# A change to a kernel

A Trainium2 kernel in raw Bass. Each change is traced through the code before it is run; then its result is given, and at the end why.

## The inputs

The reference program's inputs, by name, type and shape:

~~~text
x: float32 [50000, 128]
src: int32 [25000]
dst: int32 [25000]
edge_attr_128: float32 [25000, 128]
edge_type_8: int32 [25000]
edge_weight: float32 [25000]
L0_gnn_w1a: float32 [128, 64]
L0_gnn_b1a: float32 [64]
L0_gnn_w1b: float32 [64, 64]
L0_gnn_b1b: float32 [64]
L0_gnn_w2a: float32 [64, 256]
L0_gnn_b2a: float32 [256]
L0_gnn_w2b: float32 [256, 256]
L0_gnn_b2b: float32 [256]
L0_gnn_wl: float32 [256, 128]
L0_gnn_bl: float32 [128]
L1_gnn_bases: float32 [4, 128, 128]
L1_gnn_w_comp: float32 [8, 4]
L2_gnn_W: float32 [128, 128]
L2_gnn_bias: float32 [128]
L3_gnn_W: float32 [3, 128, 128]
L3_gnn_att_src: float32 [3, 128]
L3_gnn_att_dst: float32 [3, 128]
L3_gnn_W_e: float32 [3, 128, 128]
L3_gnn_att_edge: float32 [3, 128]
L3_gnn_bias: float32 [3, 128]
L3_gnn_ln_gamma: float32 [3, 128]
L3_gnn_ln_beta: float32 [3, 128]
~~~

## The kernel

This version passes the check below. Parts that the changes do not touch are left out, as marked.

~~~python
from contextlib import ExitStack
import numpy as np
import concourse.bass as bass
from concourse import mybir
F32 = mybir.dt.float32
I32 = mybir.dt.int32
BF16 = mybir.dt.bfloat16
ALU = mybir.AluOpType
ACT = mybir.ActivationFunctionType
AXX = mybir.AxisListType.X
N = 50000
E = 25000
D = 128
H = 64
CE = 127
G4 = 4
ROWP = 100
CHUNKS = 2 * ROWP
AG = CHUNKS // G4
SLOTS = 128 * CHUNKS
GN = 128 * G4
# ... lines 22 to 33 stand in the diff
PLAN = BATCHES, (96, 190, 290), 2.6, 2.6
LAST_PLAN = LAST_BATCHES, (280,), 3.4, 5.0
def gat_plan(batches, ready, node_time, sum_time):
    n, a = list(range(DG + 4)), list(range(AG + 6))
    pieces = [(b, part) for b in range(len(batches)) for part in range(9 if b else 8)]
    own = [(None, part) for part in range(4)]
# ... lines 40 to 66 left out
def live(k, u, lag, count):
    return not isinstance(k, int) or 0 <= UN * k + u - lag < count
# ... lines 69 to 73 left out
        self.eng, self.sem, self.per, self.j = eng, sem, per, per
# ... lines 75 to 89 left out
class Net:
# ... lines 91 to 93 left out
    def scope(self, phase):
        ctx = ExitStack()
        nc = self.nc
        def sb(name, shape, dt=F32):
            return ctx.enter_context(nc.sbuf_tensor(f"{phase}_{name}", shape, dt))
        def ps(name, shape=(128, 512)):
            return ctx.enter_context(nc.psum_tensor(f"{phase}_{name}", list(shape), F32))
        sems = []
        def sem(name):
            sems.append(nc.alloc_semaphore(name=f"{phase}_{name}"))
            return sems[-1]
# ... lines 105 to 108 left out
        return ctx, sb, ps, sem
    def part(self, name):
        mem = ExitStack()
        nc = self.nc
        def sb(n, shape, dt=F32):
            return mem.enter_context(nc.sbuf_tensor(f"{name}_{n}", shape, dt))
        def ps(n, shape=(128, 512)):
            return mem.enter_context(nc.psum_tensor(f"{name}_{n}", list(shape), F32))
        return mem, sb, ps
    def allocate(self, ctx):
# ... lines 119 to 124 stand in the diff
            return nc.dram_tensor(name, (rows, width), dt, kind="Internal").ap()
        self.ident = sb("ident", [128, 128])
        self.msgs = sb("msgs", [128, CHUNKS, XW])
        self.own_i = sb("own_i", [128, CHUNKS], I32)
        self.row_i = sb("row_i", [128, CHUNKS], I32)
        self.deg = sb("deg", [128, CHUNKS, 4])
        self.att_s = sb("att_s", [128, CHUNKS, 3])
        self.w_edge = sb("w_edge", [128, CHUNKS])
        self.w_self = sb("w_self", [128, CHUNKS])
# ... lines 134 to 145 left out
        self.t2 = dram("t_h1", SLOTS + NPAD, H)
        self.t3 = dram("t_x1", SLOTS + NPAD, D)
        self.t4 = dram("t_x2", SLOTS + 128, D)
        self.th = [dram(f"t_gat{l}", SLOTS + NPAD, XW) for l in range(3)]
        self.x3 = dram("t_x3", SLOTS + NPAD, D)
# ... lines 151 to 162 stand in the diff
        self.row4_i = sb("row4_i", [128, CHUNKS], I32)
        self.zero_id = sb("zero_id", [128, CHUNKS], I32)
        self.put_i = sb("put_i", [128, CHUNKS], I32)
        self.ty = sb("ty", [128, CHUNKS]); self.wcol = sb("wcol", [128, CHUNKS]); self.wcomp = sb("wcomp", [128, 8, 4])
        self.coef = sb("coef", [128, 4, CHUNKS])
        self.et_c = sb("et_c", [128, CHUNKS, 3])
        self.dis = sb("dis", [128, CHUNKS])
        self.far = sb("far", [ROWP, 256])
        self.iota = sb("iota", [128, 128])
# ... lines 172 to 175 left out
        self.bc = sb("bc", [128, D])
# ... lines 177 to 184 left out
        for sem, value in waits:
# ... lines 186 to 189 left out
    def nodes(self, t, k, u, lag=0, base=SLOTS):
        v = t[base:base + NPAD, :].rearrange("(g p j) f -> g p j f", p=128, j=G4)
        return v[bass.ds(UN * k + u - lag, 1), :, :, :].rearrange("g p j f -> p (g j) f")
    def weights_parts(self, sb, ps, sem):
# ... lines 194 to 197 left out
        we = sb("we", [D, 3, D]); prod = sb("prod", [D, 3, 3, D]); wraw = sb("wraw", [D, 3, D])
        bl = sb("bl", [128, 3, D]); begin = sb("begin", [1, 1]); gcol = sb("gcol", [D, 3]); mean = sb("mean", [128, 3, 3]); bcol = sb("bcol", [D, 2]); spread = sb("spread", [D, 4, D])
        ones = sb("ones", [128, 128])
# ... lines 201 to 206 stand in the diff
        cols = lambda v: v.rearrange("(t p) -> p t", p=128)
        loads = [
# ... lines 209 to 226 left out
            (self.bet[:], row(a["L3_gnn_ln_beta"][2, :])),
        ]
        def load(act):
# ... lines 230 to 241 stand in the diff
            nc.gpsimd.memset(spread[:, 3, :], 0.0).then_inc(zeroed, 1)
            nc.gpsimd.memset(begin[:], 0.0).then_inc(self.begun, 1)
            pool.wait_ge(ready, 3)
            nc.gpsimd.affine_select(out=self.ident[:], in_=self.ident[:], compare_op=ALU.not_equal,
                                    fill=1.0, base=0, pattern=[[-1, 128]],
                                    channel_multiplier=1).then_inc(ready, 1)
            nc.gpsimd.iota(self.iota[:], pattern=[[1, 128]], base=0, channel_multiplier=0,
                           allow_small_or_imprecise_dtypes=True).then_inc(ready, 1)
        def fold(dve):
# ... lines 251 to 253 left out
            dve.wait_ge(ready, 5)
# ... lines 255 to 260 left out
            nc.vector.tensor_reduce(self.wx[:, :, D], prod[:, 0], AXX, ALU.add).then_inc(folded, 1)
            nc.vector.tensor_reduce(self.wx[:, :, D + 2], prod[:, 1], AXX, ALU.add).then_inc(folded, 1)
# ... lines 263 to 269 stand in the diff
            nc.vector.tensor_reduce(mean2[:, 0:1], p_x[:, 3 * D:4 * D], AXX, ALU.add).then_inc(even, 1)
            nc.vector.tensor_reduce(mean2[:, 1:2], self.bg[:], AXX, ALU.add).then_inc(even, 1)
# ... lines 272 to 275 left out
            nc.vector.tensor_scalar(self.wg[:], p_x[:, 3 * D:4 * D], mean2[:, 0:1], None, ALU.subtract).then_inc(kept, 1)
# ... lines 277 to 279 left out
            nc.vector.tensor_scalar(self.wgam[:], self.ident[:], -1.0 / D, gcol[:, 2:3], ALU.add, ALU.mult).then_inc(kept, 1)
            dve.wait_ge(made, 1)
            nc.vector.tensor_copy(self.wc[:].rearrange("p a b -> p (a b)"), p_w[:, 0:2 * D]).then_inc(kept, 1)
            nc.vector.tensor_tensor(self.bc[:], p_w[:, 2 * D:3 * D], self.bc[:], ALU.add).then_inc(kept, 1)
# ... lines 284 to 303 left out
            nc.vector.tensor_copy(self.cxt[:], p_x[:, 0:3 * D].rearrange("p (l f) -> p l f", l=3)[:, :, 0]).then_inc(kept, 1)
        def turn(pe):
            pe.wait_ge(loaded, 16 * len(loads))
            pe.wait_ge(ready, 5)
# ... lines 308 to 311 left out
            nc.tensor.transpose(p_x[:, 3 * D:4 * D], wgr[:], self.ident[:]).then_inc(turned, 1)
# ... lines 313 to 318 left out
            for k in range(2):
                nc.tensor.matmul(p_w[:, 2 * D:3 * D], spread[:, k, :], wl[:, k, :], start=(k == 0), stop=(k == 1))
            for l in (1, 2):
                last = nc.tensor.matmul(p_c[:, (l - 1) * XW:l * XW], spread[:, 1 + l, :], self.wx[:, l, :],
                                        start=True, stop=True)
            last.then_inc(made, 1)
            pe.wait_ge(centred, 1)
# ... lines 326 to 332 stand in the diff
        rest = E - whole * RE
        dst_raw = sb("dst_raw", [ROWP, RE + 2], I32)
        raw = sb("raw", [ROWP, 2, RE], I32)
        wr = sb("wr", [ROWP, RE])
        dstf = sb("dstf", [ROWP, RE + 2])
# ... lines 338 to 344 stand in the diff
        loaded, cleared, told, v, turned, rows_done, gone = (
            sem("loaded"), sem("cleared"), sem("told"), sem("v"), sem("turned"), sem("rows_done"), sem("gone"))
        halves = lambda x: x.rearrange("p (j k) -> p j k", j=2)
        dst_loads = [
            (dst_raw[0:1, 1:RE + 2], bass.AP(tensor=a["dst"].tensor, offset=0, ap=[[RE, 1], [1, RE + 1]])),
            (dst_raw[1:whole, :], bass.AP(tensor=a["dst"].tensor, offset=RE - 1, ap=[[RE, whole - 1], [1, RE + 2]])),
            (dst_raw[whole:whole + 1, 0:rest + 1],
             bass.AP(tensor=a["dst"].tensor, offset=whole * RE - 1, ap=[[RE, 1], [1, rest + 1]])),
        ]
        other_loads = []
        for t, name in ((raw[:, 0], "src"), (raw[:, 1], "edge_type_8"), (wr[:], "edge_weight")):
# ... lines 356 to 376 stand in the diff
            sp.wait_ge(loaded, 16 * n_loads)
        def clear(pool):
            nc.gpsimd.memset(dst_raw[:], FAR).then_inc(cleared, 1)
            nc.gpsimd.memset(raw[:].rearrange("p a b -> p (a b)"), 0).then_inc(cleared, 1)
            nc.gpsimd.memset(wr[:], 0.0).then_inc(cleared, 1)
            nc.gpsimd.memset(row[:].rearrange("p a b -> p (a b)"), 0.0).then_inc(cleared, 1)
# ... lines 383 to 394 stand in the diff
            nc.gpsimd.memset(self.startneg[:], 0.0).then_inc(told, 1)
        def find(dve):
            count = [0]
            def after(ins):
                count[0] += 1
                ins.then_inc(v, 1)
# ... lines 401 to 421 stand in the diff
            dve.wait_ge(v, count[0])
            nc.vector.tensor_scalar(self.notend[:], self.end[:], -1.0, 1.0, ALU.mult, ALU.add).then_inc(v, 1)
            nc.vector.tensor_scalar(self.startneg[:], start[:], -BIG, None, ALU.mult).then_inc(v, 1)
            nc.vector.tensor_scalar(halves(row[:, 2])[:, :, 1:128], cur, float(-FAR), None, ALU.add).then_inc(v, 1)
# ... lines 426 to 428 left out
            after(nc.vector.tensor_tensor(row[:, 2], row[:, 2], self.end[:], ALU.mult))
# ... lines 430 to 445 left out
            nc.vector.tensor_copy(goes16[:], self.goes[:]).then_inc(flagged, 1)
            after(nc.vector.tensor_scalar(self.pre[:], self.preneg[:], -1.0, None, ALU.is_gt))
# ... lines 448 to 454 stand in the diff
            nc.vector.tensor_copy(both(self.q[:]), of(5)).then_inc(v, 1)
            nc.vector.tensor_copy(self.flag_rows[:].rearrange("o a b -> o (a b)"), p[6][0:1, 0:2 * ROWP]).then_inc(v, 1)
# ... lines 457 to 492 stand in the diff
            @block.gpsimd
            def _(pool):
                g_clear, g_tell, g_first = g_fill
                g_clear(pool)
                w_fill(pool)
# ... lines 498 to 500 left out
            def _(dve):
                g_find(dve)
# ... lines 503 to 511 stand in the diff
        u = i % UN
        wait(pool, freeing, i - UN + 1)
        for j in range(G4):
            self.nc.gpsimd.indirect_dma_start(
                out=ring[:, u, j, 0:width], out_offset=None, in_=table,
                in_offset=bass.IndirectOffsetOnAxis(ap=idx[:, i * G4 + j:i * G4 + j + 1], axis=0)).then_inc(arrived[u], 16)
    def resident_gather(self, idx, table, width, arrived, chunks=range(CHUNKS), **bound):
        for c in chunks:
# ... lines 520 to 561 stand in the diff
            for j in range(G4):
                last = nc.vector.bn_stats(out=st[:, j, :], in_=rows(j))
# ... lines 564 to 578 left out
    def norm_apply(self, out, rows, rs, nb, tiles=range(G4)):
# ... lines 580 to 583 left out
    def each(self, row):
        return row.rearrange("p (o f) -> p o f", o=1).to_broadcast([128, G4, row.shape[1]])
    def dense_part(self, block, sem, pool_program):
        nc, a = self.nc, self.a
        mem, sb, ps = self.part("de")
        with mem:
# ... lines 590 to 598 left out
            p_x, p_a, p_b, p_o = (ps(n) for n in ("p_x", "p_a", "p_b", "p_o"))
            p_c = ps("p_c", (128, 2, 512))
            p_h = ps("p_h", (128, 2, 512))
            arrived = [sem(f"arrived{u}") for u in range(UN)]
# ... lines 603 to 610 left out
            def _(sp):
                sp.wait_ge(s["cleared"], 1)
                def step(k, u):
                    i = UN * k + u
                    if live(k, u, 0, DG):
                        wait(sp, s["dve_r"], i - UN + 1)
                        if isinstance(i, int) and i == DG - 1:
                            sp.dma_start(x[0:last_rows, u], a["x"][(DG - 1) * GN:N, :].rearrange("(p j) f -> p j f", j=G4)).then_inc(arrived[u], 16)
                        else:
                            t = a["x"][0:(DG - 1) * GN, :].rearrange("(g p j) f -> g p j f", p=128, j=G4)
                            sp.dma_start(x[:, u], t[bass.ds(i, 1)].rearrange("g p j f -> p (g j) f")).then_inc(arrived[u], 16)
                    for lag, done, table, rows, sems in ((2, "dve_h1", self.t2, h1, out2), (5, "act_x1", self.t3, x1, out3),
                                                         (7, "act_x3", self.x3, x3, outx), (9, "dve_h0", self.th[0], h0, outh)):
                        if live(k, u, lag, DG):
                            w = (u - lag) % 2
                            sp.wait_ge(s[done], i - lag + 1)
                            sp.dma_start(self.nodes(table, k, u, lag), rows[:, w]).then_inc(sems[w], 16)
# ... lines 628 to 635 left out
            def _(pe):
                def step(k, u):
                    i = UN * k + u
                    def folded(tiles):
                        if live(k, u, 2, DG):
                            if tiles[0] == 0:
                                pe.wait_ge(s["act_c"], i - 1)
                                wait(pe, s["dve_r"], i - 2)
# ... lines 644 to 659 left out
                        nc.tensor.matmul(p_b[:, 0:256], self.w1b2[:], ha[:], start=True, stop=True).then_inc(s["pe_b"], 1)
# ... lines 661 to 744 left out
            def _(dve):
                link1 = Chain(dve, s["link1"], 7)
                link2 = Chain(dve, s["link2"], 3)
                def step(k, u):
# ... lines 749 to 775 left out
                    if live(k, u, 3, DG):
# ... lines 777 to 779 left out
                        nc.vector.tensor_tensor(r[:, w3 % 2].rearrange("p a b -> p (a b)"), p_o[:],
                                                x[:, w3].rearrange("p a b -> p (a b)"), ALU.add).then_inc(s["dve_r"], 1)
                    rows_out(0)
                    if live(k, u, 3, DG):
                        dve.wait_ge(s["dve_r"], i - 2)
# ... lines 785 to 826 left out
    def sum_chunk(self, pe, n, j, out, m, msg, carried, summed):
        wait(pe, carried, n * G4 + j)
        self.nc.tensor.matmul(out, m[:, j, :], msg, start=True, stop=True).then_inc(summed, 1)
# ... lines 830 to 835 left out
    def stored(self, eng, sems, k, u, lag):
# ... lines 837 to 846 left out
    def stored_rows(self, eng, sem, times):
        wait(eng, sem, 16 * G4 * times)
    def all_stored(self, eng, sems, count):
        for w, sem in enumerate(sems):
            eng.wait_ge(sem, 16 * ((count + len(sems) - 1 - w) // len(sems)))
    def hidden(self, g):
        t = self.msgs[0:H].rearrange("p (g c) f -> p g (c f)", c=G4)
# ... lines 854 to 860 stand in the diff
        tail = E - (AG - 1) * G4 * CE
        assert 0 < tail < CE
        with mem:
            fl = sb("fl", [128, UN, GN], BF16)
            at = sb("at", [D, 2, GN]); rt = sb("rt", [D, 2, GN]); ha = sb("ha", [H, GN]);
            xb = sb("xb", [128, 2, G4, D])
            h1 = sb("h1", [128, 2, G4, H])
            rows = sb("rows", [128, UN + 1, G4, D]); tr = sb("tr", [D, 2, GN])
            pick = sb("pick", [128, 8, CHUNKS])
            p_t = ps("p_t", (128, 2, 512)); p_x, p_e, p_r, p_a, p_b, p_h = (
                ps(n) for n in ("p_x", "p_e", "p_r", "p_a", "p_b", "p_h"))
# ... lines 872 to 882 stand in the diff
                def step(k, u):
                    i = UN * k + u
                    if live(k, u, 0, AG):
                        wait(sp, s["dve_s"], i - UN + 1)
                        f = self.flags[bass.ds(i * GN, GN)].rearrange("(o n) -> o n", o=1).to_broadcast([128, GN])
                        sp.dma_start(fl[:, u], f).then_inc(arrivedf[u], 16)
                        wait(sp, s["pe_e"], i - UN + 1)
# ... lines 890 to 896 left out
                        else:
                            v = bass.AP(tensor=attr.tensor, offset=(G4 * CE - 1) * D,
                                        ap=[[G4 * CE * D, AG - 2], [D, 128], [CE * D, G4], [1, D]])
                            sp.dma_start(rows[:, u], v[bass.ds(i - 1, 1)].rearrange("g p j f -> p (g j) f")).then_inc(arrivede[u], 16)
                    if live(k, u, 3, AG):
                        w = (u - 3) % 2
                        sp.wait_ge(s["dve_b"], i - 2)
                        sp.dma_start(self.slots(self.xd, k, u, 3), xb[:, w]).then_inc(outb[w], 16)
# ... lines 905 to 909 left out
                self.all_stored(sp, out2, AG)
                self.all_stored(sp, outb, AG)
# ... lines 912 to 936 stand in the diff
                            pe.wait_ge(s["last_e"], 16)
                            g = UN
                        else:
                            if isinstance(i, int) and i == 1:
                                pe.wait_ge(s["first_e"], 16)
                            pe.wait_ge(arrivede[v], times)
# ... lines 943 to 945 left out
                        t.then_inc(s["pe_e"], 1)
                    if live(k, u, 4, AG):
                        pe.wait_ge(s["act_a"], i - 3)
                        wait(pe, s["act_b"], i - 4)
                        nc.tensor.matmul(p_b[0:H, :], self.w1b[:], ha[:], start=True, stop=True).then_inc(s["pe_b"], 1)
                    if live(k, u, 2, AG):
                        pe.wait_ge(s["act_e"], i - 1)
                        wait(pe, s["dve_e"], i - 2)
                        for j in range(G4):
                            t = nc.tensor.matmul(p_r[:, 3 * j:3 * j + 3], tr[:, u % 2, j * D:(j + 1) * D], self.ve[:], start=True, stop=True)
                        t.then_inc(s["pe_r"], 1)
                    if live(k, u, 5, AG):
                        pe.wait_ge(s["act_b"], i - 4)
# ... lines 959 to 961 left out
                        t.then_inc(s["pe_h"], 1)
# ... lines 963 to 965 left out
            def _(act):
                def step(k, u):
                    i = UN * k + u
                    if live(k, u, 1, AG):
                        act.wait_ge(s["pe_e"], i)
                        wait(act, s["pe_r"], i - 2)
                        nc.scalar.activation(tr[:, (u - 1) % 2], p_e[:], ACT.Copy).then_inc(s["act_e"], 1)
                    if live(k, u, 3, AG):
                        act.wait_ge(s["pe_a"], i - 2)
                        wait(act, s["pe_b"], i - 3)
# ... lines 976 to 981 stand in the diff
            def _(dve):
                count = [0]
                def after(ins):
                    count[0] += 1
                    ins.then_inc(s["mix"], 1)
                    dve.wait_ge(s["mix"], count[0])
# ... lines 988 to 991 left out
                for r in range(8):
                    nc.vector.tensor_scalar(pick[:, r], self.ty[:], float(r), None, ALU.is_equal).then_inc(s["mix"], 1)
# ... lines 994 to 1001 left out
                def step(k, u):
                    i = UN * k + u
                    if live(k, u, 2, AG):
                        dve.wait_ge(s["pe_x"], i - 1)
                        dve.wait_ge(s["dve_s"], i - 1)
                        wait(dve, s["pe_a"], i - 3)
                        nc.vector.tensor_tensor(rt[:, u % 2], p_x[:], at[:, u % 2], ALU.add).then_inc(s["dve_r"], 1)
                    if live(k, u, 1, AG):
                        v, w = (u - 1) % UN, (u - 1) % 2
                        dve.wait_ge(s["pe_t"], i)
                        dve.wait_ge(arrivedf[v], 16 * (k + (0 if u < 1 else 1)))
                        wait(dve, s["dve_r"], i - 2)
                        if isinstance(i, int) and i == 1:
                            first = 0.0
                        else:
                            self.hold(dve, (s["dve_s"], i - 1))
# ... lines 1018 to 1026 stand in the diff
                                              p_r[:, 0:3 * G4].rearrange("p (c l) -> p c l", l=3)).then_inc(s["dve_e"], 1)
                    if live(k, u, 5, AG):
                        w = (u - 5) % 2
                        dve.wait_ge(s["pe_h"], i - 4)
# ... lines 1031 to 1050 stand in the diff
        with ctx:
            ring = sb("ring", [128, UN, G4, H]); xd = sb("xd", [128, UN, G4, D]); fl = sb("fl", [128, UN, GN], BF16)
            at = sb("at", [H, 2, GN]); rt = sb("rt", [H, 2, GN])
# ... lines 1054 to 1056 left out
            p_t = ps("p_t", (128, 2, 512))
            p_c0, p_c1 = (ps(n) for n in ("p_c0", "p_c1")); p_o = ps("p_o", (128, 2, 512))
# ... lines 1059 to 1079 left out
            def _(sp):
                def step(k, u):
                    i = UN * k + u
                    if live(k, u, 0, AG):
                        wait(sp, s["dve_s"], i - UN + 1)
                        f = self.flags[bass.ds(i * GN, GN)].rearrange("(o n) -> o n", o=1).to_broadcast([128, GN])
                        sp.dma_start(fl[:, u], f).then_inc(arrivedf[u], 16)
                    if live(k, u, 3, AG):
                        w = (u - 3) % UN
                        wait(sp, s["dve_y"], i - 3 - UN + 1)
                        sp.dma_start(xd[:, w], self.slots(self.xd, k, u, 3)).then_inc(arrivedx[w], 16)
# ... lines 1091 to 1188 left out
            def _(dve):
                link = Chain(dve, s["link"], 3)
                count = [0]
                def after(ins):
                    count[0] += 1
                    ins.then_inc(mix, 1)
                    dve.wait_ge(mix, count[0])
                def terms(part):
# ... lines 1197 to 1225 left out
                    if part == 3:
# ... lines 1227 to 1233 left out
                        deg = self.deg[:, :, 0]
# ... lines 1235 to 1271 left out
                        nc.vector.tensor_tensor_scan(at[:, w], fl[0:H, f], p_t[0:H, w], start, ALU.mult, ALU.add).then_inc(s["dve_s"], 1)
# ... lines 1273 to 1275 left out
                        nc.vector.tensor_tensor(rt[:, u % 2], self.hidden(i - 2), at[:, u % 2], ALU.add).then_inc(s["dve_r"], 1)
# ... lines 1277 to 1289 left out
    def phase_rgcn(self):
        nc = self.nc
        ctx, sb, ps, sem = self.scope("rg")
        with ctx:
            ring = sb("ring", [128, UN, G4, D]); x1 = sb("x1", [128, UN, G4, D])
# ... lines 1295 to 1298 left out
            p_t = ps("p_t"); p_b = [ps(f"p_b{j}") for j in range(G4)]; p_s = [ps(f"p_s{w}") for w in range(2)]
            garr = [sem(f"garr{u}") for u in range(UN)]
            arrived = [sem(f"arrived{u}") for u in range(UN)]
# ... lines 1302 to 1497 left out
    def gat_rows_out(self, rows, p_h, inv=None, half=(0, 1)):
# ... lines 1499 to 1505 left out
    def gat_att(self, rows, p_h, group, half=(0, 1)):
# ... lines 1507 to 1510 left out
    def phase_gcn(self):
        nc = self.nc
        ctx, sb, ps, sem = self.scope("gc")
        with ctx:
            ring = sb("ring", [128, UN, G4, D]); x2 = sb("x2", [128, UN, G4, D]); fl = sb("fl", [128, UN, GN], BF16)
# ... lines 1516 to 1518 left out
            p_t = ps("p_t", (128, 2, 512)); p_g = ps("p_g", (128, 2, 512)); p_x = ps("p_x"); p_h = ps("p_h", (128, 2, 512))
            garr = [sem(f"garr{u}") for u in range(UN)]
            arrived = [sem(f"arrived{u}") for u in range(UN)]
# ... lines 1522 to 1624 left out
                        nc.vector.tensor_tensor(x2[:, w], x2[:, w], self.each(self.bg[:]), ALU.add).then_inc(s["dve_b"], 1)
# ... lines 1626 to 1645 left out
                        nc.vector.tensor_tensor_scan(at[:, w], fl[:, f], p_t[:, w], start, ALU.mult, ALU.add).then_inc(s["dve_s"], 1)
# ... lines 1647 to 1657 left out
    def phase_gat(self, layer):
# ... lines 1659 to 1663 left out
        ctx, sb, ps, sem = self.scope(f"t{layer}")
        with ctx:
# ... lines 1666 to 1670 left out
            own = sb("own", [128, CHUNKS]); fill = sb("fill", [ROWP, 256]); base = sb("base", [ROWP, 256])
# ... lines 1672 to 1682 left out
            got = [sem(f"got{b}") for b in range(len(batches))]
# ... lines 1684 to 1701 left out
            halves = lambda x: x.rearrange("q (p j) -> q j p", j=2)
            msg = lambda c: self.msgs[:, c, 0:D]
# ... lines 1704 to 1744 left out
            def _(sp):
                def nodes(i):
# ... lines 1747 to 1753 left out
                def load(g):
# ... lines 1755 to 1766 left out
                def residual(k):
                    kind, g = items[k]
# ... lines 1769 to 1773 left out
                def result(k):
                    kind, g = items[k]
# ... lines 1776 to 1810 left out
            def _(pe):
                def nodes(i):
# ... lines 1813 to 1924 left out
            def _(act):
                bias = self.cxt[:, layer:layer + 1]
                def nodes(i):
# ... lines 1928 to 2002 left out
            def _(dve):
                count = [0]
                def after(ins):
                    count[0] += 1
                    ins.then_inc(v, 1)
                    dve.wait_ge(v, count[0])
# ... lines 2009 to 2029 left out
                def nodes(i):
# ... lines 2031 to 2125 left out
                def weights(b, part):
# ... lines 2127 to 2129 left out
                    turned = 3 + 6 * b
# ... lines 2131 to 2255 left out
~~~

## The check

Each version is built for the chip and then run in the instruction-level simulator with its race detector on. The run must end, and the outputs must be finite and agree with the reference within bounds. A version can fail by a data race, a semaphore race, a deadlock, NaN or inf, wrong values, a read of memory that it has not written, or a refusal by the build. The simulator fills memory that was never written with NaN and refuses most reads of bytes that still belong to an earlier tile. The race detector takes semaphore waits and drains, with what follows from them, as order. Queue order serves between TensorE's matmuls and transposes, except in the row-tile case below; on another engine it does not order a compute instruction's write after an earlier compute instruction's read, whatever the distance. It also counts as data races, when nothing orders them, two engines on one PSUM bank and 32-partition quadrant, reads included; two matmuls from different row tiles of one tiling mode into one bank and quadrant; and two Pool instructions in which different Q7 cores both read or both write the same 16 partitions, the cores being counted from each operand's start partition. A wait on an engine's compute instruction covers its earlier compute instructions. Most reads of SBUF or PSUM bytes last written under another tensor's name are refused, padding included.

## Change 1, to the kernel above

~~~diff
--- before.py
+++ after.py
@@ -22,12 +22,16 @@
 DG = -(-N // GN)
 NPAD = DG * GN
 XW = D + 4
+MW = D + 1
+COPIES = 16
+FILLS = 7
 RE = 2 * CE
 EPS = 1e-5
 FAR = 1 << 17
 BIG = 1e30
 UN = 4
 FIRST = 24
+LATE = 8
 XR = 10
 BATCHES = ((0, 32), (32, 64), (64, ROWP))
 LAST_BATCHES = ((0, ROWP),)
@@ -119,6 +123,8 @@
         nc = self.nc
         self.begun = ctx.enter_context(nc.semaphore("begun"))
         self.got = ctx.enter_context(nc.semaphore("got"))
+        self.x_copied = ctx.enter_context(nc.semaphore("x_copied"))
+        self.map_filled = ctx.enter_context(nc.semaphore("map_filled"))
         def sb(name, shape, dt=F32):
             return ctx.enter_context(nc.sbuf_tensor(name, shape, dt))
         def dram(name, rows, width, dt=F32):
@@ -151,12 +157,16 @@
         self.xd = dram("t_xd", SLOTS, D)
         self.x2 = dram("t_x2s", SLOTS, D)
         self.flags = nc.dram_tensor("t_flags", (SLOTS,), BF16, kind="Internal").ap()
-        self.where = dram("t_where", NPAD + SLOTS, 1, I32)
+        xw = nc.dram_tensor("t_xw", (NPAD * MW + SLOTS,), F32, kind="Internal").ap()
+        self.places = xw.rearrange("(r o) -> r o", o=1)
+        self.xw = xw[0:NPAD * MW].rearrange("(r w) -> r w", w=MW)
+        self.unplaced = xw[NPAD * MW:NPAD * MW + SLOTS].rearrange("(p c) -> p c", p=128)
     def allocate_early(self, ctx):
         nc = self.nc
         def sb(name, shape, dt=F32):
             return ctx.enter_context(nc.sbuf_tensor(name, shape, dt))
-        self.slot_id = sb("slot_id", [128, CHUNKS], I32)
+        self.slot_id = sb("slot_id", [128, CHUNKS])
+        self.node_row = self.deg[:].rearrange("p c o -> p (c o)")[:, 0:NPAD // 128]
         self.q = sb("q", [128, CHUNKS])
         self.src_i = sb("src_i", [128, CHUNKS], I32)
         self.dst_i = sb("dst_i", [128, CHUNKS], I32)
@@ -201,6 +211,7 @@
         p_t = ps("p_t"); p_w = ps("p_w"); p_c = ps("p_c"); p_x = ps("p_x"); mean2 = sb("mean2", [128, 6]); even = sem("even")
         loaded, ready, folded, turned, kept, made = (
             sem("w_loaded"), sem("ready"), sem("folded"), sem("w_turned"), sem("kept"), sem("made"))
+        self.nodes_told = sem("nodes_told")
         zeroed, stored, centred, columns = sem("zeroed"), sem("stored"), sem("centred"), sem("columns")
         row = lambda v: v.rearrange("(o n) -> o n", o=1).to_broadcast([128, v.shape[0]])
         rows3 = lambda v: v.rearrange("(o l) n -> o l n", o=1).to_broadcast([128, 3, D])
@@ -230,12 +241,26 @@
             with nc.allow_non_contiguous_dma(reason="columns of biases, once"):
                 for dst, src in loads:
                     act.dma_start(dst, src).then_inc(loaded, 16)
+                act.wait_ge(self.nodes_told, 1)
+                t = NPAD // 128
+                rows = self.xw[0:NPAD, D:MW].rearrange("(p t) o -> p (t o)", p=128)
+                for n in range(FILLS):
+                    part = slice(n * t // FILLS, (n + 1) * t // FILLS)
+                    act.dma_start(rows[:, part], self.node_row[:, part]).then_inc(self.map_filled, 16)
+                for n in range(COPIES):
+                    part = slice(n * N // COPIES, (n + 1) * N // COPIES)
+                    act.dma_start(self.xw[part, 0:D], a["x"][part, :]).then_inc(self.x_copied, 16)
         def store(sp):
             sp.wait_ge(zeroed, 1)
             sp.dma_start(self.t4[SLOTS:SLOTS + 128, :], spread[:, 3, :]).then_inc(stored, 16)
+            for n in range(N, NPAD, 128):
+                m = min(NPAD, n + 128)
+                sp.dma_start(self.xw[n:m, 0:D], spread[0:m - n, 3, :]).then_inc(stored, 16)
             sp.wait_ge(loaded, 16 * len(loads))
-            sp.wait_ge(stored, 16)
+            sp.wait_ge(stored, 48)
         def fill(pool):
+            nc.gpsimd.iota(self.node_row, pattern=[[1, NPAD // 128]], base=SLOTS, channel_multiplier=NPAD // 128,
+                           allow_small_or_imprecise_dtypes=True).then_inc(self.nodes_told, 1)
             nc.gpsimd.memset(self.ident[:], 0.0).then_inc(ready, 1)
             nc.gpsimd.memset(ones[:], 1.0).then_inc(ready, 1)
             nc.gpsimd.memset(self.eps[:], EPS).then_inc(ready, 1)
@@ -263,7 +288,7 @@
             nc.vector.tensor_reduce(self.ve[:], prod[:, 2], AXX, ALU.add).then_inc(folded, 1)
             for n, c in enumerate((b2b[:, 0:1], b2b[:, 1:2], bcol[:, 0:1], bcol[:, 1:2])):
                 if n == 3:
-                    dve.wait_ge(stored, 16)
+                    dve.wait_ge(stored, 48)
                 nc.vector.tensor_scalar(spread[:, n], ones[:], c, None, ALU.mult).then_inc(folded, 1)
             dve.wait_ge(turned, 1)
             nc.vector.tensor_copy(w2bt[:].rearrange("p a b -> p (a b)"), p_t[:]).then_inc(kept, 1)
@@ -326,7 +351,7 @@
             for l in range(3):
                 last = nc.tensor.transpose(p_x[:, l * D:(l + 1) * D], self.cx[:, l, 0:D], self.ident[:])
             last.then_inc(columns, 1)
-        return load, store, fill, fold, turn, stored, ready
+        return load, store, fill, fold, turn, ready
     def segments_parts(self, sb, ps, sem):
         nc, a = self.nc, self.a
         whole = E // RE
@@ -338,7 +363,7 @@
         row = sb("row", [ROWP, 6, 256])
         start = sb("start", [ROWP, 256]); pos = sb("pos", [ROWP, 256]); tmp = sb("tmp", [ROWP, 256])
         ty, wcol, wcomp = self.ty, self.wcol, self.wcomp
-        deg_tmp = sb("nodes", [128, NPAD // 128], I32)
+        far_row = sb("far_row", [128, CHUNKS], I32)
         far = self.far; goes16 = sb("goes16", [ROWP, 256], BF16); flagged = sem("flagged")
         banks = [ps(f"p{i}") for i in range(4)]
         p = [banks[n // 2][:, (n % 2) * 256:(n % 2) * 256 + 256] for n in range(7)]
@@ -356,21 +381,18 @@
             other_loads.append((t[0:whole, :], a[name][0:whole * RE].rearrange("(p k) -> p k", k=RE)))
             other_loads.append((t[whole:whole + 1, 0:rest],
                                 a[name][whole * RE:E].rearrange("(o k) -> o k", o=1)))
-        src_loads = other_loads[:2]
-        del other_loads[:2]
-        src_loaded, src_row, src_turned, src_ready = (sem(n) for n in ("src_loaded", "src_row", "src_turned", "src_ready"))
-        n_loads = len(dst_loads) + len(other_loads) + 1
+        dst_loaded, dst_row, dst_turned, dst_ready = (sem(n) for n in ("dst_loaded", "dst_row", "dst_turned", "dst_ready"))
+        n_loads = len(other_loads) + 1
         def load(sp):
             sp.wait_ge(cleared, 4)
-            for dst, src in src_loads:
-                sp.dma_start(dst, src).then_inc(src_loaded, 16)
-            for dst, src in dst_loads + other_loads:
+            for dst, src in dst_loads:
+                sp.dma_start(dst, src).then_inc(dst_loaded, 16)
+            for dst, src in other_loads:
                 sp.dma_start(dst, src).then_inc(loaded, 16)
             sp.dma_start(wcomp[:], a["L1_gnn_w_comp"].rearrange("(o r) b -> o r b", o=1).to_broadcast([128, 8, 4])).then_inc(loaded, 16)
-        def store(sp, zeroes):
-            sp.wait_ge(told, 2)
-            sp.dma_start(self.where[0:NPAD].rearrange("(p t) o -> p (t o)", p=128), deg_tmp[:]).then_inc(gone, 16)
-            sp.wait_ge(zeroes, 16)
+        def store(sp):
+            sp.wait_ge(told, 7)
+            sp.dma_start(self.unplaced, self.slot_id[:]).then_inc(gone, 16)
             sp.wait_ge(flagged, 1)
             sp.dma_start(self.flags.rearrange("(p k) -> p k", p=ROWP), goes16[:]).then_inc(gone, 16)
             sp.wait_ge(gone, 32)
@@ -383,12 +405,10 @@
         def tell(pool):
             nc.gpsimd.iota(halves(pos[:]), pattern=[[0, 2], [1, 128]], base=0, channel_multiplier=0,
                            allow_small_or_imprecise_dtypes=True).then_inc(told, 1)
-            nc.gpsimd.iota(deg_tmp[:], pattern=[[1, NPAD // 128]], base=SLOTS,
-                           channel_multiplier=NPAD // 128).then_inc(told, 1)
             nc.gpsimd.iota(self.slot_id[:], pattern=[[1, CHUNKS]], base=0,
-                           channel_multiplier=CHUNKS).then_inc(told, 1)
+                           channel_multiplier=CHUNKS, allow_small_or_imprecise_dtypes=True).then_inc(told, 1)
             nc.gpsimd.iota(self.zero_id[:], pattern=[[0, CHUNKS]], base=SLOTS, channel_multiplier=1).then_inc(told, 1)
-            nc.gpsimd.iota(self.put_i[:], pattern=[[1, CHUNKS]], base=NPAD,
+            nc.gpsimd.iota(self.put_i[:], pattern=[[1, CHUNKS]], base=NPAD * MW,
                            channel_multiplier=CHUNKS).then_inc(told, 1)
             nc.gpsimd.memset(self.end[:], 0.0).then_inc(told, 1)
             nc.gpsimd.memset(start[:], 0.0).then_inc(told, 1)
@@ -401,21 +421,20 @@
                 dve.wait_ge(v, count[0])
             both = lambda t: t.rearrange("q (p j) -> q j p", j=2)
             of = lambda n: p[n][:, 0:CHUNKS].rearrange("q (j p) -> q j p", j=2)
-            dve.wait_ge(src_loaded, 32)
+            dve.wait_ge(dst_loaded, 16 * len(dst_loads))
             dve.wait_ge(cleared, 4)
-            nc.vector.tensor_copy(halves(row[:, 0])[:, :, 1:128], halves(raw[:, 0])).then_inc(src_row, 1)
-            dve.wait_ge(src_turned, 1)
-            after(nc.vector.tensor_copy(both(self.src_i[:]), of(0)))
-            nc.vector.memset(self.src_i[0:1, :], 0).then_inc(src_ready, 1)
+            after(nc.vector.tensor_copy(dstf[:], dst_raw[:]))
+            cur = halves(dstf[:, 1:RE + 1])
+            nc.vector.tensor_scalar(halves(row[:, 1])[:, :, 1:128], cur, float(N - 1), None, ALU.min).then_inc(dst_row, 1)
+            dve.wait_ge(dst_turned, 1)
+            nc.vector.tensor_copy(both(self.dst_i[:]), of(1)).then_inc(dst_ready, 1)
             dve.wait_ge(loaded, 16 * n_loads)
-            dve.wait_ge(told, 8)
-            after(nc.vector.tensor_copy(dstf[:], dst_raw[:]))
+            dve.wait_ge(told, 7)
             after(nc.vector.memset(dstf[0:1, 0:1], -1.0))
-            cur = halves(dstf[:, 1:RE + 1])
             at = lambda t: halves(t[:])[:, :, 1:128]
             nc.vector.tensor_tensor(at(start), cur, halves(dstf[:, 0:RE]), ALU.not_equal).then_inc(v, 1)
             nc.vector.tensor_tensor(at(self.end), cur, halves(dstf[:, 2:RE + 2]), ALU.not_equal).then_inc(v, 1)
-            nc.vector.tensor_scalar(halves(row[:, 1])[:, :, 1:128], cur, float(N - 1), None, ALU.min).then_inc(v, 1)
+            nc.vector.tensor_copy(halves(row[:, 0])[:, :, 1:128], halves(raw[:, 0])).then_inc(v, 1)
             nc.vector.tensor_copy(halves(row[:, 3])[:, :, 1:128], halves(wr[:])).then_inc(v, 1)
             nc.vector.tensor_copy(halves(row[:, 4])[:, :, 1:128], halves(raw[:, 1])).then_inc(v, 1)
             count[0] += 5
@@ -448,7 +467,7 @@
             after(nc.vector.memset(halves(far[:])[:, :, 0], -BIG))
             after(nc.vector.tensor_scalar(halves(far[:])[:, :, 1:128], cur, float(FAR), -BIG, ALU.is_ge, ALU.mult))
             dve.wait_ge(turned, 1)
-            nc.vector.tensor_copy(both(self.dst_i[:]), of(1)).then_inc(v, 1)
+            nc.vector.tensor_copy(both(self.src_i[:]), of(0)).then_inc(v, 1)
             nc.vector.tensor_copy(both(self.own_i[:]), of(2)).then_inc(v, 1)
             nc.vector.tensor_copy(both(wcol[:]), of(3)).then_inc(v, 1)
             nc.vector.tensor_copy(both(ty[:]), of(4)).then_inc(v, 1)
@@ -457,36 +476,38 @@
             count[0] += 6
             dve.wait_ge(v, count[0])
             after(nc.vector.tensor_scalar(self.flag_goes[:], self.flag_rows[:, 0, :], -1.0, None, ALU.is_gt))
-            after(nc.vector.tensor_tensor(self.put_i[:], self.own_i[:], self.put_i[:], ALU.min))
-        def turn_src(pe):
-            pe.wait_ge(src_row, 1)
+            after(nc.vector.memset(self.src_i[0:1, :], N))
+            after(nc.vector.tensor_scalar(far_row[:], self.own_i[:], float(MW), float(D), ALU.mult, ALU.add))
+            after(nc.vector.tensor_tensor(self.put_i[:], far_row[:], self.put_i[:], ALU.min))
+        def turn_dst(pe):
+            pe.wait_ge(dst_row, 1)
             for j in range(2):
-                t = nc.tensor.transpose(p[0][:, j * ROWP:(j + 1) * ROWP], row[:, 0, j * 128:(j + 1) * 128], self.ident[0:ROWP, 0:ROWP])
-            t.then_inc(src_turned, 1)
+                t = nc.tensor.transpose(p[1][:, j * ROWP:(j + 1) * ROWP], row[:, 1, j * 128:(j + 1) * 128], self.ident[0:ROWP, 0:ROWP])
+            t.then_inc(dst_turned, 1)
         def gather_first(pool):
-            pool.wait_ge(src_ready, 1)
-            self.resident_gather(self.src_i, a["x"], D, self.got, range(FIRST))
+            pool.wait_ge(dst_ready, 1)
+            self.resident_gather(self.dst_i, a["x"], D, self.got, range(FIRST))
         def turn(pe):
             pe.wait_ge(rows_done, 1)
             idp = self.ident[0:ROWP, 0:ROWP]
-            for n in range(1, 6):
+            for n in (0, 2, 3, 4, 5):
                 for j in range(2):
                     nc.tensor.transpose(p[n][:, j * ROWP:(j + 1) * ROWP], row[:, n, j * 128:(j + 1) * 128], idp)
             nc.tensor.transpose(p[6][0:1, 0:ROWP], self.preneg[:, 255:256], idp)
             nc.tensor.transpose(p[6][0:1, ROWP:2 * ROWP], self.open[:, 0:1], idp).then_inc(turned, 1)
-        return load, store, (clear, tell, gather_first), find, (turn_src, turn)
+        return load, store, (clear, tell, gather_first), find, (turn_dst, turn)
     def phase_start(self):
         nc = self.nc
         ctx, sb, ps, sem = self.scope("st")
         with ctx:
-            w_load, w_store, w_fill, w_fold, w_turn, zeroes, ready = self.weights_parts(sb, ps, sem)
+            w_load, w_store, w_fill, w_fold, w_turn, ready = self.weights_parts(sb, ps, sem)
             g_load, g_store, g_fill, g_find, g_turn = self.segments_parts(sb, ps, sem)
             block = ctx.enter_context(nc.Block())
             @block.sync
             def _(sp):
                 g_load(sp)
                 w_store(sp)
-                g_store(sp, zeroes)
+                g_store(sp)
             @block.scalar
             def _(act):
                 w_load(act)
@@ -503,9 +524,9 @@
                 w_fold(dve)
             @block.tensor
             def _(pe):
-                turn_src, turn_rest = g_turn
+                turn_dst, turn_rest = g_turn
                 pe.wait_ge(ready, 5)
-                turn_src(pe)
+                turn_dst(pe)
                 turn_rest(pe)
                 w_turn(pe)
     def gather_group(self, pool, i, idx, table, ring, width, arrived, freeing):
@@ -520,42 +541,29 @@
             self.nc.gpsimd.indirect_dma_start(
                 out=self.msgs[:, c, 0:width], out_offset=None, in_=table,
                 in_offset=bass.IndirectOffsetOnAxis(ap=idx[:, c:c + 1], axis=0), **bound).then_inc(arrived, 16)
-    def slot_gathers(self, pool, ring, sem, arrived, turned, copied):
+    def slot_gathers(self, pool, ring, sem, arrived, turned, taken):
         nc, a = self.nc, self.a
-        got, mapped = self.got, sem("g_mapped")
-        self.map_taken, self.zeroed = sem("g_taken"), sem("g_zeroed")
+        mapped = sem("g_mapped")
         def rows(i):
             u = i % UN
             if i >= UN:
                 pool.wait_ge(turned, i - UN + 1)
-                pool.wait_ge(copied, i - UN + 1)
+                pool.wait_ge(taken, i - UN + 1)
             for j in range(G4):
                 nc.gpsimd.indirect_dma_start(
-                    out=ring[:, u, j, :], out_offset=None, in_=a["x"],
-                    in_offset=bass.IndirectOffsetOnAxis(ap=self.dst_i[:, i * G4 + j:i * G4 + j + 1], axis=0)).then_inc(arrived[u], 16)
-        def look(c):
-            nc.gpsimd.indirect_dma_start(
-                out=self.row_i[:, c:c + 1], out_offset=None, in_=self.where,
-                in_offset=bass.IndirectOffsetOnAxis(ap=self.src_i[:, c:c + 1], axis=0)).then_inc(self.map_taken, 16)
-        self.resident_gather(self.src_i, a["x"], D, got, range(FIRST, CHUNKS))
+                    out=ring[:, u, j, :], out_offset=None, in_=self.xw,
+                    in_offset=bass.IndirectOffsetOnAxis(ap=self.src_i[:, i * G4 + j:i * G4 + j + 1], axis=0)).then_inc(arrived[u], 16)
+        self.resident_gather(self.dst_i, a["x"], D, self.got, range(FIRST, CHUNKS - LATE))
+        pool.wait_ge(self.map_filled, 16 * FILLS)
         for c in range(CHUNKS):
             nc.gpsimd.indirect_dma_start(
-                out=self.where, out_offset=bass.IndirectOffsetOnAxis(ap=self.put_i[:, c:c + 1], axis=0),
+                out=self.places, out_offset=bass.IndirectOffsetOnAxis(ap=self.put_i[:, c:c + 1], axis=0),
                 in_=self.slot_id[:, c:c + 1], in_offset=None).then_inc(mapped, 16)
-        for i in range(UN):
+        self.resident_gather(self.dst_i, a["x"], D, self.got, range(CHUNKS - LATE, CHUNKS))
+        pool.wait_ge(self.x_copied, 16 * COPIES)
+        pool.wait_ge(mapped, 16 * CHUNKS)
+        for i in range(AG):
             rows(i)
-        pool.wait_ge(got, 16 * CHUNKS)
-        for n in range(2):
-            pool.dma_start(self.msgs[0:1, n * ROWP:(n + 1) * ROWP, 0:D],
-                           self.t4[SLOTS:SLOTS + ROWP, :].rearrange("(o c) f -> o c f", o=1)).then_inc(self.zeroed, 16)
-        pool.wait_ge(mapped, 16 * CHUNKS)
-        ahead = CHUNKS - (AG - UN)
-        for c in range(ahead):
-            look(c)
-        for i in range(UN, AG):
-            rows(i)
-            look(ahead + i - UN)
-        pool.wait_ge(self.map_taken, 16 * CHUNKS)
     def norm_part(self, part, rows, st, mv, inv, chain):
         nc = self.nc
         if part == 0:
@@ -854,7 +862,7 @@
         if isinstance(g, int):
             return t[:, g, 0:GN]
         return t[:, bass.ds(g, 1), 0:GN].rearrange("p o f -> p (o f)")
-    def gin1_part(self, block, sem, xd, arrived, turned, copied):
+    def gin1_part(self, block, sem, xs, arrived, turned, taken):
         nc, a = self.nc, self.a
         mem, sb, ps = self.part("g1")
         attr = a["edge_attr_128"]
@@ -872,11 +880,11 @@
             arrivedf = [sem(f"arrivedf{u}") for u in range(UN)]
             arrivede = [sem(f"arrivede{u}") for u in range(UN)]
             out2 = [sem(f"out2_{u}") for u in range(2)]; outb = [sem(f"outb_{u}") for u in range(2)]
-            names = ("pe_t", "pe_e", "pe_r", "pe_a", "pe_b", "pe_h", "act_e", "act_a", "act_b", "dve_s", "dve_r", "dve_e",
+            names = ("pe_x", "pe_e", "pe_r", "pe_a", "pe_b", "pe_h", "dve_b", "act_e", "act_a", "act_b", "dve_s", "dve_r", "dve_e",
                      "dve_h", "least", "blank", "first_e", "last_e", "mix", "blank_rows")
             s = {n: sem(n) for n in names}
-            s["pe_x"], s["dve_b"] = turned, copied
-            msg = lambda c: self.msgs[:, bass.ds(c, 1), 0:D].rearrange("p o f -> p (o f)")
+            s["pe_t"], s["dve_row"] = turned, taken
+            own = lambda c: self.msgs[:, bass.ds(c, 1), 0:D].rearrange("p o f -> p (o f)")
             @block.sync
             def _(sp):
                 sp.dma_start(self.t2[SLOTS + N:SLOTS + N + 128, :], self.t4[SLOTS:SLOTS + 128, 0:H]).then_inc(s["blank_rows"], 16)
@@ -912,25 +920,25 @@
                 sp.wait_ge(s["blank_rows"], 16)
             @block.tensor
             def _(pe):
-                pe.wait_ge(self.zeroed, 32)
+                pe.wait_ge(self.got, 16 * CHUNKS)
                 def step(k, u):
                     i = UN * k + u
                     v, w = (u - 1) % UN, (u - 1) % 2
                     times = 16 * (k + (0 if u < 1 else 1))
                     if live(k, u, 1, AG):
+                        pe.wait_ge(arrived[v], G4 * times)
                         wait(pe, s["dve_s"], i - 2)
                         for j in range(G4):
-                            t = nc.tensor.transpose(p_t[:, w, j * D:(j + 1) * D], msg((i - 1) * G4 + j), self.ident[:])
+                            t = nc.tensor.transpose(p_t[:, w, j * D:(j + 1) * D], xs[:, v, j, 0:D], self.ident[:])
                         t.then_inc(s["pe_t"], 1)
                     if live(k, u, 3, AG):
                         pe.wait_ge(s["dve_r"], i - 2)
                         wait(pe, s["act_a"], i - 3)
                         nc.tensor.matmul(p_a[0:H, :], self.w1a[:], rt[:, (u - 3) % 2], start=True, stop=True).then_inc(s["pe_a"], 1)
                     if live(k, u, 1, AG):
-                        pe.wait_ge(arrived[v], G4 * times)
                         wait(pe, s["dve_r"], i - 1)
                         for j in range(G4):
-                            t = nc.tensor.transpose(p_x[:, j * D:(j + 1) * D], xd[:, v, j, :], self.ident[:])
+                            t = nc.tensor.transpose(p_x[:, j * D:(j + 1) * D], own((i - 1) * G4 + j), self.ident[:])
                         t.then_inc(s["pe_x"], 1)
                         wait(pe, s["act_e"], i - 1)
                         if isinstance(i, int) and i == AG:
@@ -976,6 +984,7 @@
                         nc.scalar.activation(ha[:], p_a[0:H, :], ACT.Relu, bias=self.b1a[:]).then_inc(s["act_a"], 1)
                     if live(k, u, 4, AG):
                         act.wait_ge(s["pe_b"], i - 3)
+                        act.wait_ge(s["dve_b"], i - 3)
                         nc.scalar.activation(self.hidden(i - 4), p_b[0:H, :], ACT.Relu, bias=self.b1b[:]).then_inc(s["act_b"], 1)
                 steps(act, AG, 4, step, 2)
             @block.vector
@@ -1018,9 +1027,13 @@
                             first = at[:, u % 2, GN - 1:GN]
                         nc.vector.tensor_tensor_scan(at[:, w], fl[:, v], p_t[:, w], first, ALU.mult, ALU.add).then_inc(s["dve_s"], 1)
                     if live(k, u, 2, AG):
-                        dve.wait_ge(arrived[(u - 2) % UN], 16 * G4 * (k + (0 if u < 2 else 1)))
+                        dve.wait_ge(self.got, 16 * CHUNKS)
                         self.stored(dve, outb, k, u, 2)
-                        nc.vector.tensor_tensor(xb[:, u % 2], xd[:, (u - 2) % UN], self.each(self.bc[:]), ALU.add).then_inc(s["dve_b"], 1)
+                        nc.vector.tensor_tensor(xb[:, u % 2], self.msgs[:, bass.ds((i - 2) * G4, G4), 0:D], self.each(self.bc[:]),
+                                                ALU.add).then_inc(s["dve_b"], 1)
+                    if live(k, u, 1, AG):
+                        dve.wait_ge(arrived[v], 16 * G4 * (k + (0 if u < 1 else 1)))
+                        nc.vector.tensor_copy(self.row_i[:, bass.ds((i - 1) * G4, G4)], xs[:, v, :, D]).then_inc(s["dve_row"], 1)
                     if live(k, u, 2, AG):
                         dve.wait_ge(s["pe_r"], i - 1)
                         nc.vector.tensor_copy(self.et_c[:, bass.ds((i - 2) * G4, G4), :],
@@ -1031,20 +1044,18 @@
                         self.stored(dve, out2, k, u, 5)
                         nc.vector.tensor_copy(h1[:, w].rearrange("p a b -> p (a b)"), p_h[:, 0:G4 * H]).then_inc(s["dve_h"], 1)
                 steps(dve, AG, 5, step, 2)
-                dve.wait_ge(self.map_taken, 16 * CHUNKS)
-                nc.vector.memset(self.row_i[0:1, :], SLOTS + N).then_inc(s["least"], 1)
-                dve.wait_ge(s["least"], 1)
+                dve.wait_ge(s["dve_row"], AG)
                 nc.vector.tensor_tensor(self.row4_i[:], self.row_i[:], self.zero_id[:], ALU.min).then_inc(s["least"], 1)
     def phase_dense_gin1(self):
         nc = self.nc
         ctx, sb, ps, sem = self.scope("dg")
         with ctx:
-            ring = sb("g_ring", [128, UN, G4, D])
+            ring = sb("g_ring", [128, UN, G4, MW])
             block = ctx.enter_context(nc.Block())
             arrived = [sem(f"g_arrived{u}") for u in range(UN)]
-            turned, copied = sem("g1_turned"), sem("g1_copied")
-            self.dense_part(block, lambda n: sem("de_" + n), lambda pool: self.slot_gathers(pool, ring, sem, arrived, turned, copied))
-            self.gin1_part(block, lambda n: sem("g1_" + n), ring, arrived, turned, copied)
+            turned, taken = sem("g1_turned"), sem("g1_taken")
+            self.dense_part(block, lambda n: sem("de_" + n), lambda pool: self.slot_gathers(pool, ring, sem, arrived, turned, taken))
+            self.gin1_part(block, lambda n: sem("g1_" + n), ring, arrived, turned, taken)
     def phase_gin2(self):
         nc = self.nc
         ctx, sb, ps, sem = self.scope("g2")
~~~

### Trace

1. Hunks in order.
- Constants: adds `MW` = 129, `COPIES` = 16, `FILLS` = 7, `LATE` = 8.
- `allocate`: semaphores `x_copied` and `map_filled`. DRAM `t_where` becomes `t_xw` (F32, NPAD*MW + SLOTS), with views `places`, `xw` and `unplaced`.
- `allocate_early`: `slot_id` becomes F32, and `node_row` aliases `deg`.
- Weights: `nodes_told`; 7 map fills and 16 row copies on the Activation queue; zero rows stored by SP; `stored` goes from 16 to 48.
- Segments: the early path carries dst instead of src. `told` falls to 7, `far_row` replaces `deg_tmp`, and PSUM `p[1]` is turned early instead of `p[0]`.
- `slot_gathers`: `msgs` now holds dst rows, the ring holds 129-wide src rows, and the lookup gathers go.
- `gin1_part`: `xs`/`own` swap roles, `turned` becomes `pe_t`, `taken` becomes `dve_row`, and ACT gains a wait on `dve_b`.

2. Sizes. DG = 98, so NPAD = 50176 and NPAD//128 = 392. SLOTS = 25600. `deg` has 800 columns per partition, so the 392 of `node_row` fit. `xw` has 50176*129 = 6472704 elements, and `unplaced` adds 25600. `iota` writes SLOTS + 392p + t, at most 75775, exact in fp32. The ring grows by 4*4*4 = 64 bytes, and `far_row` is smaller than the tile it replaces.

3. Map fill. `rows = self.xw[0:NPAD, D:MW].rearrange("(p t) o -> p (t o)", p=128)` has steps 129 for t and size 1 for o. Each fill takes 56 columns, n = 0 giving 0:56 and n = 6 giving 336:392. Node 392p + t receives SLOTS + 392p + t, which is the old default. Does a size-1 inner axis merge with a stride of 129? Arithmetically it is one dimension of step 129; the builder's handling is not printed. Descriptors are one per element: 8 partitions * 56 = 448 per engine plus one, far below 65,535. The DMA follows `act.wait_ge(self.nodes_told, 1)`, and the iota increments that semaphore, so the bytes are written first.

4. Does anything overwrite `deg` while the fills read it? The printed lines show no write of `deg` in `phase_start` or gin1; its writers are left out. Pool waits `map_filled` 112 before the scatters, so later phases come after the fills.

5. Zero rows. `range(50000, 50176, 128)` gives 50000:50128 and 50128:50176, hence 128 and 48 partitions of `spread[..., 3, :]`. With the `t4` store that is three DMAs, so 48 is the total. DVE overwrites `spread[:, 3]` only after `dve.wait_ge(stored, 48)`, and SP waits for 48 as well. SP's stores need only `zeroed` from Pool, so no cycle arises there.

6. Semaphore totals in segments. `told` now counts pos, slot_id, zero_id, put_i, end, start, startneg: seven, as both waits ask. `gone` has two stores, 32. `other_loads` has six entries and `n_loads` is 7, matching seven increments. `dst_loaded` is 48 for three loads. The group before `count[0] += 5` holds start, end, row 0, row 3, row 4: five. The last group replaces `dst_i` by `src_i`, so its six stand.

7. Early dst path. DVE copies `dst_raw` to `dstf` under `after`, then writes row 1 and increments `dst_row`. PE transposes both halves into `p[1]`, and DVE copies `of(1)` to `dst_i` and increments `dst_ready`. Columns 0 and 128 of row 1 were zeroed under `cleared`. The later `memset(dstf[0:1, 0:1], -1.0)` touches a column that `cur` does not read.
Could PE's later transposes into `p[0]`, in the same bank, meet the read of `p[1]`? DVE no longer waits for that read itself. PE's `pe.wait_ge(rows_done, 1)` is met by a later DVE compute instruction, and a wait on an engine's compute instruction covers its earlier compute instructions. The loop `(0, 2, 3, 4, 5)` leaves `p[1]` alone. No conflict.
Pool's wait on `dst_ready` needs only `cleared`, `ready` and the loads, all earlier on its own queue or on others.

8. Index arithmetic. `far_row` = own*129 + 128. For own = 49999 that is 6449999, exact below 2^24. For own = FAR = 131072 it is 16908416, above 2^24, where fp32 may round; the following `ALU.min` with `put_i` (at most 6498303) discards it. So a real end slot scatters `slot_id` into column 128 of its node's row and any other into its own `unplaced` element. `put_i` was ready under `told` 7, and `own_i` under `v`.
`src_i[0:1, :]` becomes N after the `v` wait. Row N of `xw` holds zeros and SLOTS + N, because no dst equals N. This replaces both the zeroing DMAs of `msgs` row 0 and the memset of `row_i` row 0.

9. DRAM order in `xw`. Scatters touch column 128 and `unplaced`; copies touch columns 0:128, so the two may overlap in time without sharing an element. Scatters follow `map_filled` 112 on the same elements, and `unplaced` was awaited under `gone`. The gathers of whole rows follow `x_copied` 256 and `mapped` 3200, both full totals. The Trainium skill says only the full increment means that data landed; these waits are of that form. Copy parts are 3125 rows: n = 0 gives 0:3125, n = 15 gives 46875:50000, so every row below N is written.

10. Dst gathers: 0:24, 24:192, 192:200, together 200 chunks, `got` 3200. PE waits `got` before its loop and DVE before each xb, so both see full `msgs`.

11. Ring. `rows(4)` waits `turned` 1 and `taken` 1, meaning group 0 was transposed and its place column copied. `rows(49)` uses slot 1 and waits 46, covering group 45. In PE at i = 1, v = 0, times = 16, wait 64; at i = 4, u = 0, v = 3, times = 16 * k = 16; at i = 50, k = 12, u = 2, v = 1, times = 16 * 13 = 208, and slot 1 receives groups 1, 5, ..., 49, thirteen. All agree. DVE uses the same formula, and no later group on that semaphore starts before both consumers passed.

12. `hidden` now overwrites `msgs` that DVE also reads for xb. `act.wait_ge(s["dve_b"], i - 3)` for group i - 4 means count group + 1, so the xb read is finished. The PE read of `own` precedes `pe_x`, which `dve_r`, `pe_a`, `act_a` and `pe_b` carry to ACT. `hidden(g)` spans 512 of the 528 floats of group g only. Other groups are disjoint.

13. Could the new ACT wait close a cycle? DVE makes xb for group i - 4 two steps earlier. It needs `got`, and the older `outb` store, which SP issues after an earlier `dve_b`. None of these needs the awaited `act_b`. The row copy waits for the same arrival that the scan's `pe_t` already needed.

14. `xs[:, v, :, D]` is [128, 4] and matches the `row_i` slice; values reach at most 75775, so fp32 to int32 is exact. `v` is set in the earlier block under the same condition. Fifty increments meet `dve.wait_ge(s["dve_row"], AG)`, after which `row4_i` takes the same minimum as before. Uses of the removed `map_taken` or `zeroed` in omitted lines cannot be seen.

15. Weighing: no printed line gives a failure. The riskiest new access is ACT's write of `hidden` over `msgs` still used as dst rows, closed by `act.wait_ge(s["dve_b"], i - 3)`; next is the row gather, closed by the `x_copied` and `mapped` waits. The residual doubts are the merged size-1 axis and the unseen writers of `deg`. The forecast is a pass.

Verdict before the run: it passes the check (chance of passing: 77 in 100).

### Result

The version passed the check. It also gave the right result on a Trainium2 chip.

## Why change 1 passed

A near version was refused by the build:

~~~text
AssertionError: ran out of SBUF while allocating tensor g2_run4 (dt.float32[1, 4, 101]); need 1616B, have 1088B (base=228256, top=229344)
  line 2258, in kernel: resnorm_gnn(nc, args, out)
  line 2238, in resnorm_gnn: net.phase_gin2()
  line 1072, in phase_gin2: edge4 = sb("edge4", [1, 4, ROWP]); run4 = sb("run4", [1, 4, ROWP + 1]); in4 = sb("in4", [ROWP, 4]); one = sb("one", [1, 1])
  line 102, in sb: return ctx.enter_context(nc.sbuf_tensor(f"{phase}_{name}", shape, dt))
~~~

From that version to this one (the hunks that bear on the fault; 6 others are left out):

~~~diff
--- before.py
+++ after.py
@@ -164,5 +167,5 @@
             return ctx.enter_context(nc.sbuf_tensor(name, shape, dt))
         self.slot_id = sb("slot_id", [128, CHUNKS])
-        self.node_row = sb("node_row", [128, NPAD // 128])
+        self.node_row = self.deg[:].rearrange("p c o -> p (c o)")[:, 0:NPAD // 128]
         self.q = sb("q", [128, CHUNKS])
         self.src_i = sb("src_i", [128, CHUNKS], I32)
~~~

The easiest break was SBUF space in a later phase. The map needs 392 fp32 node places per partition, 1568 bytes. Here `self.node_row = self.deg[:].rearrange("p c o -> p (c o)")[:, 0:NPAD // 128]` borrows them from `deg`, which has 800 columns. `slot_id` keeps its size with the new dtype, so the early allocations do not grow.

The near version had `self.node_row = sb("node_row", [128, NPAD // 128])`, a tile of its own that is still held when `phase_gin2` allocates. Its message names `g2_run4`: 4 * 101 * 4 = 1616 bytes needed, 1088 left, 528 short. Giving back 1568 leaves 2656, so that tile fits with 1040 over. The message states the rule: an allocation must fit what is left.

The alias needs `deg` to stay unwritten until the fills end. `pool.wait_ge(self.map_filled, 16 * FILLS)` covers what comes after the scatters; the printed lines show no earlier writer.

For the data, `pool.wait_ge(self.x_copied, 16 * COPIES)` and `pool.wait_ge(mapped, 16 * CHUNKS)` precede the row gathers, and `act.wait_ge(s["dve_b"], i - 3)` keeps `hidden` from overwriting dst rows that are still to be read.

The trace in hindsight. The forecast was right. Steps 9, 11 and 12 decided it, closing the row gathers, the ring reuse and the overwritten `msgs`. Recounted: 6472704 elements, 75775, 6449999, 16908416 and 6498303 hold, as do the totals 48, 3200 and 256.

Step 2 saw that `node_row` fits in `deg` but formed no total for `phase_gin2`, where a separate tile of 1568 bytes would have failed. Step 4 rested on left-out lines for writers of `deg`, step 7 on the unprinted `rows_done` increment, and step 14 on unseen uses of `map_taken` and `zeroed`. The pass settles the merged size-1 axis, for simulator and chip, and those unseen uses. The chip's right result agrees, though one right run does not prove an order.

To carry over. When a change adds a tile that stays allocated for the whole kernel, check the space in the later phases as well; when it aliases an existing tile instead, check that the borrowed bytes have no other writer until the last reader is awaited.
